# Conditioned transformer block with adapter, attention and GELU MLP, eight batches

A Trainium2 kernel in raw Bass, and a series of changes to it. Each change is traced through the code, then its result is given.

The kernel runs eight batches through a software pipeline written as one instruction stream per engine, each made, after a startup part, of `phase1(i, par_)` and `phase2(i, par_)` calls. While batch i goes through its scores and `ACT.Exp`, batch i+1 gets its row maxima, batch i+2 goes through the adapter and first normalisation, and batches i-1 and i-2 finish attention output and the MLP. At startup the condition-dependent delta weights stream through the three slots of `ring` as 16 chunks, followed by `wf1`, `wf2` and `wo`; `ring` and `arena` are then reused for activations. The projections and the MLP use high and low F32R parts of each operand, and eight PSUM banks are shared by name. All order between engines comes from semaphores; startup waits mostly name their counts directly, and per-batch targets are computed by `nth(b, n, k)`, that is n counts per batch plus k.

## The inputs

The reference program's inputs, by name, type and shape:

~~~text
x: float32 [8, 256, 256]
cond_256: float32 [8, 64]
fside_BxS_0: float32 [8, 256]
L0_cond_Wd: float32 [128, 256]
L0_cond_bd: float32 [128]
L0_cond_Wu: float32 [256, 128]
L0_cond_bu: float32 [256]
L0_cond_Wdd: float32 [32768, 64]
L0_cond_bdd: float32 [32768]
L0_cond_Wdu: float32 [32768, 64]
L0_cond_bdu: float32 [32768]
L1_cond_W_t1: float32 [256, 64]
L1_cond_b_t1: float32 [256]
L1_cond_W_t2: float32 [256, 256]
L1_cond_b_t2: float32 [256]
L1_cond_W_c: float32 [1536, 256]
L1_cond_b_c: float32 [1536]
L1_cond_W_qkv: float32 [768, 256]
L1_cond_b_qkv: float32 [768]
L1_cond_W_o: float32 [256, 256]
L1_cond_b_o: float32 [256]
L1_cond_W_f1: float32 [1024, 256]
L1_cond_b_f1: float32 [1024]
L1_cond_W_f2: float32 [256, 1024]
L1_cond_b_f2: float32 [256]
~~~

## The kernel

This version passes the check below. Parts that the changes do not touch are left out, as marked.

~~~python
import concourse.bass as bass
from concourse import mybir
from contextlib import ExitStack
FP32 = mybir.dt.float32
F32R = mybir.dt.float32r
ALU = mybir.AluOpType
ACT = mybir.ActivationFunctionType
AX = mybir.AxisListType
B = 8
P = 256
D = 256
BN = 128
HC = 64
NH, DH = 16, 16
F = 1024
KT = D // 128
TT = P // 128
FT = F // 128
EPS = 1e-5
DELTA_SCALE = 0.1
G, HALF, PP = 2, 2, 4
SET = G * HALF
STK = 3 * DH
MROW = 2 * STK
STACK_DMAS = 3 * HALF
HI_PARTS = ((0, 1, 2), (0, 2, 1))
KH = 2
NCHUNK = 16
CHUNK = 2048
RING = 3
C_BD, C_BT1, C_BT2, C_EMB = 0, 1, 3, 5
C_BC = C_EMB + KT * B
C_BQKV = C_BC + 8 * B
C_BF1 = C_BQKV + 6 * B
C_END = C_BF1 + FT * B
T_G1, T_QB, T_KB, T_VB, T_G2, T_F1 = 0, 2, 4, 6, 8, 10
NPAR = 18
NPAR_A = 6
SM_STEPS = NH // 2 * TT
ST_STEPS = NH
SET_STEPS = ST_STEPS // SET
S_BANKS = 3
B_Q, B_K, B_V = 1, 2, 0
M0, M1 = 3, 4
VAL = 5
X, Y = 6, 7
F1_BANKS = (Y, X, Y, X)
def build(nc, x_tok, x_feat, cols_in, hbd_in, ident_in, base_in, small_w, wc_in, wqkv_in, wf1_in, wdelta_in,
          wf2_in, wo_in, rows_in, bcrow_in, out):
    ctx = ExitStack()
    with ctx:
        def sb(name, shape, dt=FP32):
            return ctx.enter_context(nc.sbuf_tensor(name, shape, dt))
        def sem(name):
            return ctx.enter_context(nc.semaphore(name))
        wqkv = [sb(f"wqkv_{p}", [128, KT, 3 * D], F32R) for p in ("hi", "lo")]
        wo = [sb(f"wo_{p}", [128, KT, D], F32R) for p in ("hi", "lo")]
        wf1 = [sb(f"wf1_{p}", [128, KT, F], F32R) for p in ("hi", "lo")]
        wf2 = [sb(f"wf2_{p}", [128, FT, D], F32R) for p in ("hi", "lo")]
        k_stack = [sb(f"k_stack{i}", [128, PP, G, P], F32R) for i in range(2)]
        q_stack = [sb(f"q_stack{i}", [128, HALF, PP, G, P], F32R) for i in range(2)]
        ring = sb("ring", [128, RING, CHUNK])
        probs = [ring[:, i, :].rearrange("p (j t q) -> p j t q", j=PP, t=TT) for i in range(2)]
        gelu_f = ring[:, 0, :].rearrange("p (f n) -> p f n", f=FT)
        a2y, h2T_f = [ring[:, 2, i * 512:(i + 1) * 512].rearrange("p (k n) -> p k n", k=KT) for i in (2, 3)]
        x2 = [ring[:, 2, i * 512:(i + 1) * 512].rearrange("p (t n) -> p t n", t=TT) for i in range(2)]
        g_hi = sb("g_hi", [128, FT, P], F32R)
        g_lo = sb("g_lo", [128, FT, P], F32R)
        qk_parts = g_hi[:, :, :].rearrange("p (w h g) n -> p w h g n", w=2, h=2)
        arena = sb("arena", [128, 6656])
        wc = arena[:, 0:3072].rearrange("p (k n) -> p k n", k=KT)
        wqkv_f = arena[:, 3072:4608].rearrange("p (k n) -> p k n", k=KT)
        wt1 = arena[0:HC, 4608:4864]
        wt2 = arena[:, 4864:5376].rearrange("p (k n) -> p k n", k=KT)
        cond_t = arena[0:HC, 5376:5376 + B]
        wf1_f = ring[:, NCHUNK % RING, :].rearrange("p (k n) -> p k n", k=KT)
        def tile(at):
            return arena[:, at:at + 512].rearrange("p (t n) -> p t n", t=2)
        x_in = [tile(0), tile(512)]
        h1T_f = tile(1024)
        xT = tile(1536)
        h1 = tile(2048)
        h2 = tile(2560)
        o_tok = tile(3072)
        a12 = [tile(3584), tile(4096)]
        v_aug = [arena[:, 4608 + i * 1024:5632 + i * 1024].rearrange("p (t h n) -> p t h n", t=TT, h=NH)
                 for i in range(2)]
        o_aug = sb("o_aug", [128, SET, P])
        dtmp = o_aug[:, :, :].rearrange("p (i s) n -> p i (s n)", i=2)
        w_ad = sb("w_ad", [128, B, 2 * D])
        base = sb("base", [128, 1024])
        downT = base[:, 512:768]
        wd_cur = base[:, 768:1024].rearrange("p (k n) -> p k n", k=KT)
        a1bo = base[:, 0:256]
        a2bf2 = base[:, 256:512]
        h1T = [sb(f"h1T_{p}", [128, KT, P], F32R) for p in ("hi", "lo")]
        h2T = [sb(f"h2T_{p}", [128, KT, P], F32R) for p in ("hi", "lo")]
        oT = [sb(f"oT_{p}", [128, KT, P], F32R) for p in ("hi", "lo")]
        ident = sb("ident", [128, 128])
        hbd = sb("hbd", [128, KH, 32])
        cols = sb("cols", [128, C_END])
        rows = sb("rows", [128, 3, D])
        par = sb("par", [128, B, NPAR])
        par_a = sb("par_a", [128, NPAR_A])
        par_t = [sb(f"par_t{i}", [128, NPAR - NPAR_A]) for i in range(2)]
# ... lines 106 to 124 left out
        PS = ctx.enter_context(nc.psum_tensor("PS", [128, 8, 512], FP32))
        def bank(n):
            return PS[:, n, :]
        qk_scr = nc.dram_tensor("qk_scr", (2, 128, 3, G * P), FP32).ap()
        a_scr = nc.dram_tensor("a_scr", (B, 2 * D), FP32).ap()
        x1_scr = nc.dram_tensor("x1_scr", (B, P, D), FP32).ap()
# ... lines 131 to 135 left out
        (delta_done, delta_copied, deltaT_done, delta_ready) = map(sem, (
            "delta_done", "delta_copied", "deltaT_done", "delta_ready"))
        (pe_cond, act_cond, dve_cond, w_hi, w_lo, init_done, pool_init, ones_set) = map(sem, (
            "pe_cond", "act_cond", "dve_cond", "w_hi", "w_lo", "init_done", "pool_init",
            "ones_set"))
        (xb_ready, wd_ready, pa_ready, pt_ready, down_done, relu_ready, up_done, x1_ready, st1_ready, rs1_ready,
         h1_ready, h1tr_done, h1T_hi, h1T_lo, q_done, q_hi, q_lo, k_done, k_hi, k_lo, v_done, v_ready) = map(sem, (
            "xb_ready", "wd_ready", "pa_ready", "pt_ready", "down_done", "relu_ready", "up_done", "x1_ready",
            "st1_ready", "rs1_ready", "h1_ready", "h1tr_done", "h1T_hi", "h1T_lo", "q_done", "q_hi", "q_lo",
            "k_done", "k_hi", "k_lo", "v_done", "v_ready"))
        (q_saved, k_saved, q_stacked, k_stacked, sm_done, sm_read, mtr_done, negmaxT_ready, m_stacked, st_done,
         exp_done, pv_done, o_copied, otr_done, rden_ready, o_ready, ontr_done, oT_hi, oT_lo, wo_done) = map(sem, (
            "q_saved", "k_saved", "q_stacked", "k_stacked", "sm_done", "sm_read", "mtr_done", "negmaxT_ready",
            "m_stacked", "st_done", "exp_done", "pv_done", "o_copied", "otr_done", "rden_ready", "o_ready",
            "ontr_done", "oT_hi", "oT_lo", "wo_done"))
# ... lines 151 to 157 left out
        def nth(b, n, k):
            return b * n + k
        def real(b):
            return not isinstance(b, int) or 0 <= b < B
        def later(b, n=1):
            return not isinstance(b, int) or b >= n
        def one(b):
            return b.unsqueeze(1).to_broadcast([128, TT, D])
        block = ctx.enter_context(nc.Block())
        @block.sync
        def _(sp):
            def load_chunk(n):
                if n >= RING:
                    if n - RING < NCHUNK:
                        sp.wait_ge(delta_done, n - RING + 1)
                src = wdelta_in[n] if n < NCHUNK else (wf1_in, wf2_in, wo_in)[n - NCHUNK]
                sp.dma_start(ring[:, n % RING, 0:src.shape[1]], src).then_inc(ld_ring[n % RING], 16)
            def load_front(b, par_):
                if later(b):
# ... lines 177 to 181 left out
                sp.dma_start(x_in[par_], x_tok[bass.ds(b, 1)].rearrange("o (t p) n -> p (o t) n", p=128))\
                  .then_inc(ld_x, 16)
            def save_x1(b, par_):
                sp.wait_ge(x1_ready, nth(b, 1, 1))
                sp.dma_start(x1_scr[bass.ds(b, 1)].rearrange("o (t p) n -> p (o t) n", p=128), x_in[par_])\
                  .then_inc(x1_saved, 16)
            def store(b, par_):
                sp.wait_ge(x3_ready, nth(b, 1, 1))
                sp.dma_start(out[bass.ds(b, 1)].rearrange("o (t p) n -> p (o t) n", p=128), x2[par_])\
                  .then_inc(stored, 16)
# ... lines 192 to 220 left out
            def phase1(i, par_):
                if real(i + 2):
                    load_front(i + 2, par_)
                if real(i + 1):
                    save_qk(i + 1, 0, q_hi, q_lo, q_saved, q_stacked)
                if real(i):
                    sp.wait_ge(negmaxT_ready, nth(i, 1, 1))
                    sp.dma_start(q_stack[par_][MROW:MROW + 1].rearrange("o a j g n -> o (a j g) n").bitcast(FP32),
                                 negmaxT[:, :].bitcast(FP32)).then_inc(m_stacked, 16)
                if real(i + 1):
                    save_qk(i + 1, 1, k_hi, k_lo, k_saved, k_stacked)
                    stack(i + 1, 0, q_stack[1 - par_], q_saved, q_stacked)
                    stack(i + 1, 1, k_stack[1 - par_], k_saved, k_stacked)
            def phase2(i, par_):
                if real(i - 2):
                    store(i - 2, par_)
                if real(i):
                    load_residual(i, par_)
                if real(i + 2):
                    save_x1(i + 2, par_)
            sp.dma_start(cols[:, :], cols_in).then_inc(ld_const, 16)
            sp.dma_start(hbd[:, :, :], hbd_in).then_inc(ld_const, 16)
            sp.dma_start(arena[:, 4608:5376 + B], small_w).then_inc(ld_small, 16)
            load_chunk(0)
            sp.dma_start(base[:, :], base_in).then_inc(ld_const, 16)
            sp.dma_start(ident[:, :], ident_in).then_inc(ld_const, 16)
            load_chunk(1)
            sp.dma_start(wc, wc_in).then_inc(ld_wc, 16)
            sp.dma_start(a_sb[:, :], bcrow_in).then_inc(ld_wc, 16)
            load_chunk(2)
            sp.dma_start(wqkv_f, wqkv_in).then_inc(ld_wqkv, 16)
            for n in range(3, 8):
                load_chunk(n)
            sp.dma_start(rows[:, :, :], rows_in).then_inc(ld_rows, 16)
            for n in range(8, NCHUNK):
                load_chunk(n)
                if n == 9:
                    sp.wait_ge(pe_cond, 4)
                    load_front(0, 0)
                if n == 13:
                    load_front(1, 1)
            for n in range(NCHUNK, NCHUNK + 3):
                load_chunk(n)
            sp.wait_ge(dve_cond, 3)
            sp.dma_start(a_scr, a_sb[:, :]).then_inc(a_saved, 16)
            save_x1(0, 0)
            save_x1(1, 1)
            save_qk(0, 0, q_hi, q_lo, q_saved, q_stacked)
            save_qk(0, 1, k_hi, k_lo, k_saved, k_stacked)
            sp.wait_ge(pool_init, 5)
            stack(0, 0, q_stack[0], q_saved, q_stacked)
            stack(0, 1, k_stack[0], k_saved, k_stacked)
            load_front(2, 0)
            save_qk(1, 0, q_hi, q_lo, q_saved, q_stacked)
            save_qk(1, 1, k_hi, k_lo, k_saved, k_stacked)
            stack(1, 0, q_stack[1], q_saved, q_stacked)
            stack(1, 1, k_stack[1], k_saved, k_stacked)
            sp.wait_ge(negmaxT_ready, 1)
            sp.dma_start(q_stack[0][MROW:MROW + 1].rearrange("o a j g n -> o (a j g) n").bitcast(FP32),
                         negmaxT[:, :].bitcast(FP32)).then_inc(m_stacked, 16)
            sp.wait_ge(a_saved, 16)
            sp.wait_ge(w_lo, 4)
            phase2(0, 0)
            phase1(1, 1)
            phase2(1, 1)
            with sp.Fori(2, B - 3, 2) as j:
                for u in range(2):
                    phase1(j + u, u)
                    phase2(j + u, u)
            for i in range(B - 2, B + 2):
                phase1(i, i % 2)
                phase2(i, i % 2)
            sp.wait_ge(stored, 16 * B)
        @block.gpsimd
        def _(pool):
            def rstd(b, st_ready, mv, ve, ve_ready, rs, rs_ready):
                pool.wait_ge(st_ready, nth(b, 1, 1))
                pool.tensor_tensor(ve[:, :], mv[:, :, 1], eps[:, :], ALU.add).then_inc(ve_ready, 1)
                pool.wait_ge(ve_ready, nth(b, 1, 1))
                pool.tensor_tensor(rs[:, :], ve[:, :], neghalf[:, :], ALU.pow).then_inc(rs_ready, 1)
            def biased(b, par_):
                pool.wait_ge(ld_x, nth(b, 16, 16))
                pool.tensor_tensor(x_in[par_], x_in[par_], one(rows[:, 0, :]), ALU.add).then_inc(xb_ready, 1)
            def rstd_front(b):
                rstd(b, st1_ready, mv1, ve1, ve1_ready, rs1, rs1_ready)
            def residual(b, par_):
                if later(b):
                    pool.wait_ge(x2b_ready, nth(b, 1, 0))
                pool.wait_ge(ld_a12, nth(b, 16, 16))
                pool.tensor_tensor(a1bo, a12[par_][:, 0, :], rows[:, 1, :], ALU.mult).then_inc(abias_ready, 1)
                pool.tensor_tensor(a2bf2, a12[par_][:, 1, :], rows[:, 2, :], ALU.mult).then_inc(abias_ready, 1)
                pool.wait_ge(ld_x2, nth(b, 16, 16))
                pool.wait_ge(abias_ready, nth(b, 2, 1))
                pool.tensor_tensor(x2[par_], x2[par_], one(a1bo), ALU.add).then_inc(x2base_ready, 1)
            def residual_end(b, par_):
                rstd(b, st2_ready, mv2, ve2, ve2_ready, rs2, rs2_ready)
                pool.wait_ge(h2_ready, nth(b, 1, 1))
                pool.wait_ge(abias_ready, nth(b, 2, 2))
                pool.tensor_tensor(x2[par_], x2[par_], one(a2bf2), ALU.add).then_inc(x2b_ready, 1)
            def mlp_end(c, par_):
                pool.wait_ge(a2y_ready, nth(c, 1, 1))
                pool.wait_ge(x2b_ready, nth(c, 1, 1))
                pool.tensor_tensor(x2[par_], x2[par_], a2y, ALU.add).then_inc(x3_ready, 1)
            def low(b, lo, whole, hi, ready, lo_ready):
                pool.wait_ge(ready, nth(b, 1, 1))
                pool.tensor_tensor(lo[:, :, :], whole, hi[:, :, :].bitcast(FP32), ALU.subtract).then_inc(lo_ready, 1)
            def phase1(i, par_):
                if real(i - 1):
                    residual(i - 1, 1 - par_)
                if real(i + 2):
                    biased(i + 2, par_)
                if real(i - 1):
                    residual_end(i - 1, 1 - par_)
            def phase2(i, par_):
                if real(i - 2):
                    mlp_end(i - 2, par_)
                if real(i - 1):
                    low(i - 1, h2T[1], h2T_f, h2T[0], h2T_f_ready, h2T_lo)
                if real(i + 2):
                    rstd_front(i + 2)
                    low(i + 2, h1T[1], h1T_f, h1T[0], h1T_f_ready, h1T_lo)
            pool.memset(neghalf[:, :], -0.5).then_inc(pool_init, 1)
            pool.memset(scrap[:, :], 0.0).then_inc(pool_init, 1)
            pool.memset(eps[:, :], EPS).then_inc(pool_init, 1)
            for i in range(2):
                pool.memset(q_stack[i][:, :, :, :, :].bitcast(FP32), 0.0).then_inc(pool_init, 1)
            pool.wait_ge(ld_rows, 16)
            pool.wait_ge(pool_init, 5)
            biased(0, 0)
            biased(1, 1)
            rstd_front(0)
            rstd_front(1)
            low(0, h1T[1], h1T_f, h1T[0], h1T_f_ready, h1T_lo)
            low(1, h1T[1], h1T_f, h1T[0], h1T_f_ready, h1T_lo)
            biased(2, 0)
            phase2(0, 0)
# ... lines 357 to 366 left out
        def _(act):
            def relu(b, at):
                act.wait_ge(down_done, nth(b, 1, 1))
                if isinstance(b, int) and b == 1:
                    act.wait_ge(up_done, 1)
                act.activation(downT, PS[:, at, 0:P], ACT.Relu, bias=cols[:, C_BD:C_BD + 1]).then_inc(relu_ready, 1)
            def tiles(out, at, func, column=None, scale=False):
                for f in range(KT):
                    kw = {} if column is None else {"scale" if scale else "bias": column(f)}
                    last = act.activation(out[:, f, :], PS[:, at, f * P:(f + 1) * P], func, **kw)
                return last
            def h1T_high(b, at):
                act.wait_ge(h1tr_done, nth(b, 1, 1))
                act.wait_ge(pa_ready, nth(b, 1, 1))
                for out_, done in ((h1T[0], h1T_hi), (h1T_f, h1T_f_ready)):
                    tiles(out_, at, ACT.Copy, lambda f: par_a[:, T_G1 + f:T_G1 + f + 1], scale=True).then_inc(done, 1)
            def h2T_high(b, par_):
                act.wait_ge(h2tr_done, nth(b, 1, 1))
                for out_, done in ((h2T[0], h2T_hi), (h2T_f, h2T_f_ready)):
                    tiles(out_, Y, ACT.Copy, lambda f: par_t[par_][:, T_G2 - NPAR_A + f:T_G2 - NPAR_A + f + 1],
                          scale=True).then_inc(done, 1)
            def q_high(b):
                act.wait_ge(q_done, nth(b, 1, 1))
                if later(b):
                    act.wait_ge(q_saved, nth(b, 32, 0))
                tiles(qk_parts[:, 0, 0], B_Q, ACT.Identity, lambda f: par_a[:, T_QB + f:T_QB + f + 1]).then_inc(q_hi, 1)
            def k_high(b):
                act.wait_ge(k_done, nth(b, 1, 1))
                if later(b):
                    act.wait_ge(k_saved, nth(b, 32, 0))
                tiles(qk_parts[:, 1, 0], B_K, ACT.Identity, lambda f: par_a[:, T_KB + f:T_KB + f + 1]).then_inc(k_hi, 1)
            def copy_v(b, par_):
                act.wait_ge(v_done, nth(b, 1, 1))
                for t in range(TT):
                    last = act.activation(v_aug[par_][:, t, :, 0:DH],
                                          PS[:, B_V, t * D:(t + 1) * D].rearrange("p (h n) -> p h n", n=DH), ACT.Copy)
                last.then_inc(v_ready, 1)
            def copy_negmax(i):
                act.wait_ge(mtr_done, nth(i, 1, 1))
                if later(i):
                    act.wait_ge(m_stacked, nth(i, 16, 0))
                act.activation(negmaxT[:, :], PS[0:NH, X, 0:P], ACT.Copy).then_inc(negmaxT_ready, 1)
            def copy_o(i, pair_):
                act.wait_ge(pv_done, nth(i, SET, 2 * pair_ + 2))
                act.activation(o_aug[:, 2 * pair_:2 * pair_ + 2, :].rearrange("p s n -> p (s n)"), bank(VAL), ACT.Copy)\
                   .then_inc(o_copied, 1)
            def table(func):
                act.activation(scrap[:, 1:2], scrap[:, 0:1], func)
            def phase1(i, par_):
                b, a, c = i + 1, i - 1, i - 2
                if real(b):
                    q_high(b)
                if real(a):
                    copy_o(a, 1)
                if real(i):
                    copy_negmax(i)
                if real(b):
                    k_high(b)
                    copy_v(b, 1 - par_)
                if real(c):
                    table(ACT.Gelu_apprx_tanh)
                if real(a):
                    act.wait_ge(ontr_done, nth(a, 1, 1))
                    act.wait_ge(pt_ready, nth(a, 1, 1))
                    tiles(oT[0], M0, ACT.Identity, lambda f: par_t[1 - par_][:, f:f + 1]).then_inc(oT_hi, 1)
                if real(c):
                    for m in range(4):
                        act.wait_ge(f1_done, nth(c, 4, m + 1))
                        for f in range(2):
                            col = T_F1 - NPAR_A + 2 * m + f
                            last = act.activation(gelu_f[:, 2 * m + f, :], PS[:, F1_BANKS[m], f * P:(f + 1) * P],
                                                  ACT.Gelu_apprx_tanh, bias=par_t[par_][:, col:col + 1])
                        last.then_inc(gelu_done, 1)
                    if real(i):
                        table(ACT.Exp)
            def phase2(i, par_):
                a, c = i - 1, i - 2
                if not real(i):
                    if real(a):
                        h2T_high(a, 1 - par_)
                    return
                if real(c):
                    act.wait_ge(g_lo_done, nth(c, 4, 4))
                for n in range(ST_STEPS):
                    s, j = n // SET_STEPS, n % SET_STEPS
                    act.wait_ge(st_done, nth(i, ST_STEPS, n + 1))
                    if s >= 2 and j == 0:
                        act.wait_ge(pv_done, nth(i, SET, s - 1))
                    act.activation(probs[s % 2][:, j].rearrange("p t q -> p (t q)"), bank(n % S_BANKS), ACT.Exp,
                                   scale=DH ** -0.5).then_inc(exp_done, 1)
                    if n == 0 and real(i + 2):
                        relu(i + 2, X)
                    if n == 3 and real(a):
                        h2T_high(a, 1 - par_)
                    if n == 11:
                        copy_o(i, 0)
                    if n == 12 and real(i + 2):
                        h1T_high(i + 2, X)
            def copy_delta(n):
                act.wait_ge(delta_done, 2 * n + 2)
                if n >= 2:
                    act.wait_ge(deltaT_done, n - 1)
                act.activation(dtmp[:, n % 2, :], bank(n % 2), ACT.Copy).then_inc(delta_copied, 1)
            def weights_high(n, w):
                act.wait_ge(ld_ring[n % RING], 16 * (n // RING + 1))
                size = w[0].shape[1] * w[0].shape[2]
                act.activation(w[0][:, :, :].rearrange("p k n -> p (k n)"), ring[:, n % RING, 0:size], ACT.Copy)\
                   .then_inc(w_hi, 1)
            act.wait_ge(ld_const, 16 * 4)
            act.wait_ge(pe_cond, 1)
            for f in range(KT):
                last = act.activation(s1[:, f, :], PS[:, M1, f * B:(f + 1) * B], ACT.Silu,
                                      bias=cols[:, C_BT1 + f:C_BT1 + f + 1])
            last.then_inc(act_cond, 1)
            act.wait_ge(dve_cond, 1)
            act.activation(s2[:, :, :], z2[:, :, :], ACT.Silu).then_inc(act_cond, 1)
            copy_delta(0)
            copy_delta(1)
            act.wait_ge(ld_wqkv, 16)
            act.activation(wqkv[0][:, :, :], wqkv_f, ACT.Copy).then_inc(w_hi, 1)
            for n in range(2, NCHUNK // 2):
                copy_delta(n)
                if n == 5:
                    relu(0, X)
            relu(1, Y)
            h1T_high(0, X)
            q_high(0)
            k_high(0)
            copy_v(0, 0)
            h1T_high(1, Y)
            weights_high(NCHUNK, wf1)
            q_high(1)
            k_high(1)
            copy_v(1, 1)
            weights_high(NCHUNK + 1, wf2)
            weights_high(NCHUNK + 2, wo)
            copy_negmax(0)
            act.wait_ge(pool_init, 5)
            act.wait_ge(w_lo, 4)
            phase2(0, 0)
            phase1(1, 1)
            phase2(1, 1)
            with act.Fori(2, B - 3, 2) as j:
                for u in range(2):
                    phase1(j + u, u)
                    phase2(j + u, u)
            for i in range(B - 2, B + 2):
                phase1(i, i % 2)
                phase2(i, i % 2)
        @block.vector
        def _(dve):
            def cut(lo, x, hi):
                return dve.tensor_tensor(lo, x, hi.bitcast(FP32), ALU.subtract)
            def stats(b, x, ready, bn, bn_ready, mv, st_ready):
                dve.wait_ge(ready, nth(b, 1, 1))
                for t in range(TT):
                    last = dve.bn_stats(bn[:, t, :], x[:, t, :])
                last.then_inc(bn_ready, 1)
                dve.wait_ge(init_done, 1)
                dve.wait_ge(bn_ready, nth(b, 1, 1))
                for t in range(TT):
                    last = dve.bn_aggr(mv[:, t, :], bn[:, t, :])
                last.then_inc(st_ready, 1)
            def normalise(b, h, x, mv, rs, rs_ready, h_ready):
                dve.wait_ge(rs_ready, nth(b, 1, 1))
                for t in range(TT):
                    last = dve.tensor_scalar(h[:, t, :], x[:, t, :], mv[:, t, 0:1], rs[:, t:t + 1],
                                             ALU.subtract, ALU.mult)
                last.then_inc(h_ready, 1)
            def low_part(b, hi_ready, lo_ready, lo, hi, at, column, op):
                dve.wait_ge(hi_ready, nth(b, 1, 1))
                for f in range(KT):
                    last = dve.scalar_tensor_tensor(lo[:, f, :], PS[:, at, f * P:(f + 1) * P], column(f),
                                                    hi[:, f, :].bitcast(FP32), op, ALU.subtract)
                last.then_inc(lo_ready, 1)
            def adapter_down(b):
                if later(b):
                    dve.wait_ge(down_done, nth(b, 1, 0))
                dve.tensor_copy(wd_cur, w_ad[:, bass.ds(b, 1), 0:D].rearrange("p o (k n) -> p (o k) n", k=KT))\
                   .then_inc(wd_ready, 1)
            def parameters_a(b):
                if later(b):
                    dve.wait_ge(k_hi, nth(b, 1, 0))
                    dve.wait_ge(k_lo, nth(b, 1, 0))
                dve.tensor_copy(par_a[:, :], par[:, bass.ds(b, 1), 0:NPAR_A].rearrange("p o n -> p (o n)"))\
                   .then_inc(pa_ready, 1)
            def x1_stats(b, par_, at):
                dve.wait_ge(up_done, nth(b, 1, 1))
                dve.wait_ge(xb_ready, nth(b, 1, 1))
                dve.tensor_tensor(x_in[par_], bank(at).rearrange("p (t n) -> p t n", t=TT), x_in[par_], ALU.add)\
                   .then_inc(x1_ready, 1)
                stats(b, x_in[par_], x1_ready, bn1, bns1_ready, mv1, st1_ready)
            def norm1(b, par_):
                if later(b):
                    dve.wait_ge(h1tr_done, nth(b, 1, 0))
                normalise(b, h1, x_in[par_], mv1, rs1, rs1_ready, h1_ready)
            def q_low(b):
                low_part(b, q_hi, q_lo, qk_parts[:, 0, 1], qk_parts[:, 0, 0], B_Q,
                         lambda f: par_a[:, T_QB + f:T_QB + f + 1], ALU.add)
            def k_low(b):
                low_part(b, k_hi, k_lo, qk_parts[:, 1, 1], qk_parts[:, 1, 0], B_K,
                         lambda f: par_a[:, T_KB + f:T_KB + f + 1], ALU.add)
            def o_divided(a, par_):
                dve.wait_ge(otr_done, nth(a, 1, 1))
                o4 = PS[:, M0:M0 + 2, :].rearrange("p t (h n) -> p t h n", n=32)
                dve.reciprocal(rden[:, :, :], o4[:, :, :, DH]).then_inc(rden_ready, 1)
                dve.wait_ge(rden_ready, nth(a, 1, 1))
                for t in range(TT):
                    last = dve.tensor_tensor(o_tok[:, t, :].rearrange("p (h n) -> p h n", n=DH), o4[:, t, :, 0:DH],
                                             rden[:, t, :].unsqueeze(2).to_broadcast([128, NH, DH]), ALU.mult)
                last.then_inc(o_ready, 1)
            def residual(a, par_):
                dve.wait_ge(wo_done, nth(a, 1, 1))
                dve.wait_ge(x2base_ready, nth(a, 1, 1))
                dve.tensor_tensor(h2, bank(M1).rearrange("p (t n) -> p t n", t=TT), one(a12[par_][:, 0, :]), ALU.mult)\
                   .then_inc(a1o_ready, 1)
                dve.wait_ge(a1o_ready, nth(a, 1, 1))
                dve.tensor_tensor(x2[par_], x2[par_], h2, ALU.add).then_inc(x2_ready, 1)
            def gelu_cut(c, m):
                dve.wait_ge(gelu_done, nth(c, 4, m + 1))
                two = slice(2 * m, 2 * m + 2)
                dve.tensor_copy(g_hi[:, two, :], gelu_f[:, two, :]).then_inc(g_hi_done, 1)
                dve.wait_ge(g_hi_done, nth(c, 4, m + 1))
                cut(g_lo[:, two, :], gelu_f[:, two, :], g_hi[:, two, :]).then_inc(g_lo_done, 1)
            def mlp_end(c, par_):
                dve.wait_ge(f2_done, nth(c, 1, 1))
                if later(c):
                    dve.wait_ge(x3_ready, nth(c, 1, 0))
                dve.tensor_tensor(a2y, bank(VAL).rearrange("p (t n) -> p t n", t=TT), one(a12[par_][:, 1, :]), ALU.mult)\
                   .then_inc(a2y_ready, 1)
            def phase1(i, par_):
                b, a, c = i + 1, i - 1, i - 2
                if real(b):
                    q_low(b)
                if real(a):
                    if later(a, 2):
                        dve.wait_ge(gelu_done, nth(a - 1, 4, 0))
                    dve.tensor_copy(par_t[1 - par_][:, :], par[:, bass.ds(a, 1), NPAR_A:NPAR].rearrange("p o n -> p (o n)"))\
                       .then_inc(pt_ready, 1)
                if real(a):
                    o_divided(a, 1 - par_)
                if real(b):
                    k_low(b)
                if real(a):
                    low_part(a, oT_hi, oT_lo, oT[1], oT[0], M0, lambda f: par_t[1 - par_][:, f:f + 1], ALU.add)
                if real(c):
                    if real(b):
                        dve.wait_ge(q_saved, nth(b, 32, 32))
                    gelu_cut(c, 0)
                if real(a):
                    residual(a, 1 - par_)
                if real(c):
                    gelu_cut(c, 1)
                if real(a):
                    stats(a, x2[1 - par_], x2_ready, bn2, bns2_ready, mv2, st2_ready)
                if real(c):
                    if real(b):
                        dve.wait_ge(k_saved, nth(b, 32, 32))
                    gelu_cut(c, 2)
                if real(a):
                    normalise(a, h2, x2[1 - par_], mv2, rs2, rs2_ready, h2_ready)
                if real(c):
                    gelu_cut(c, 3)
                if real(i + 2):
                    adapter_down(i + 2)
                    parameters_a(i + 2)
            def row_max(b, n):
                s, t, j = n // 4, n // 2 % 2, 2 * (n % 2)
                g, half = s // HALF, s % HALF
                at = half * PP * G + j * G + g
                dve.wait_ge(sm_done, nth(b, SM_STEPS, n + 1))
                dve.tensor_reduce(negmax[:, t, at:at + G + 1:G], bank(M0 + n % 2).rearrange("p (j n) -> p j n", j=2),
                                  AX.X, ALU.max, negate=True).then_inc(sm_read, 1)
            def phase2(i, par_):
                a, c = i - 1, i - 2
                if real(c):
                    mlp_end(c, par_)
                for n in range(SM_STEPS):
                    if real(i + 1):
                        row_max(i + 1, n)
                    if n == 4 and real(i + 2):
                        x1_stats(i + 2, par_, X)
                    if n == 6 and real(i + 2):
                        norm1(i + 2, par_)
            for i in range(2):
# ... lines 652 to 670 left out
            def weights_low(n, w):
                size = w[0].shape[1] * w[0].shape[2]
                dve.wait_ge(w_hi, 2 + n - NCHUNK)
                cut(w[1][:, :, :].rearrange("p k n -> p (k n)"), ring[:, n % RING, 0:size],
                    w[0][:, :, :].rearrange("p k n -> p (k n)")).then_inc(w_lo, 1)
            add_delta(0)
# ... lines 677 to 737 left out
        def _(pe):
            def three(out, terms, first=True, last=True, **kw):
                n = len(terms)
                for i, (lhs, rhs) in enumerate(terms):
                    for a, c in ((0, 0), (0, 1), (1, 0)):
                        m = pe.matmul(out, lhs[a], rhs[c], start=first and i == 0 and a == c == 0,
                                      stop=last and i == n - 1 and a == 1, **kw)
                return m
            def pair(x, *at):
                return [p[at] for p in x]
            full = slice(None)
            def down(b, at):
                pe.wait_ge(ld_xT, nth(b, 16, 16))
                pe.wait_ge(wd_ready, nth(b, 1, 1))
                for k in range(KT):
                    m = pe.matmul(PS[:, at, 0:P], wd_cur[:, k, :], xT[:, k, :], start=k == 0, stop=k == KT - 1)
                m.then_inc(down_done, 1)
            def up(b, at):
                pe.wait_ge(relu_ready, nth(b, 1, 1))
                for t in range(TT):
                    m = pe.matmul(PS[:, at, t * D:(t + 1) * D], downT[:, t * 128:(t + 1) * 128],
                                  w_ad[:, bass.ds(b, 1), D:2 * D].rearrange("p o n -> p (o n)"), start=True, stop=True)
                m.then_inc(up_done, 1)
            def transpose4(out, x):
                for f in range(KT):
                    for t in range(TT):
                        m = pe.transpose(out[:, f * P + t * 128:f * P + (t + 1) * 128], x[:, t, f * 128:(f + 1) * 128],
                                         ident[:, :])
                return m
            def h1_transpose(b, at):
                pe.wait_ge(h1_ready, nth(b, 1, 1))
                transpose4(bank(at), h1).then_inc(h1tr_done, 1)
            def h2_transpose(a):
                pe.wait_ge(h2_ready, nth(a, 1, 1))
                transpose4(bank(Y), h2).then_inc(h2tr_done, 1)
            def project_tile(w, at, g):
                c = slice((w * G + g) * 128, (w * G + g + 1) * 128)
                return three(PS[:, at, g * P:(g + 1) * P],
                             [(pair(wqkv, full, k, c), pair(h1T, full, k, full)) for k in range(KT)])
            def project_q():
                project_tile(0, B_Q, 0)
                project_tile(0, B_Q, 1).then_inc(q_done, 1)
            def project_k(between=None):
                project_tile(1, B_K, 0)
                if between is not None:
                    o_transpose(between)
                project_tile(1, B_K, 1).then_inc(k_done, 1)
# ... lines 785 to 790 left out
            def negmax_transpose(i):
                pe.wait_ge(sm_read, nth(i, SM_STEPS, SM_STEPS))
                for t in range(TT):
                    m = pe.transpose(PS[0:NH, X, t * 128:(t + 1) * 128], negmax[:, t, :], ident[:, :])
                m.then_inc(mtr_done, 1)
# ... lines 796 to 802 left out
            def o_back(a):
                pe.wait_ge(o_ready, nth(a, 1, 1))
                transpose4(bank(M0), o_tok).then_inc(ontr_done, 1)
# ... lines 806 to 824 left out
            def mlp_out(c):
                for k in range(FT):
                    if k % 2 == 0:
                        pe.wait_ge(g_lo_done, nth(c, 4, k // 2 + 1))
                    for t in range(TT):
                        col = slice(t * 128, (t + 1) * 128)
                        m = three(PS[:, VAL, t * D:(t + 1) * D],
                                  [(pair((g_hi, g_lo), full, k, col), pair(wf2, full, k, full))],
                                  first=k == 0 and t == 0, last=k == FT - 1, skip_group_check=True)
                m.then_inc(f2_done, 1)
            def max_step(b, par_, n):
                s, t, j = n // 4, n // 2 % 2, 2 * (n % 2)
                g, half = s // HALF, s % HALF
                if n == 0:
                    pe.wait_ge(q_stacked, nth(b, STACK_DMAS * 16, STACK_DMAS * 16))
                    pe.wait_ge(k_stacked, nth(b, STACK_DMAS * 16, STACK_DMAS * 16))
                if n == 1 and later(b, 2):
                    pe.wait_ge(a1o_ready, nth(b - 2, 1, 1))
                if n >= 2:
# ... lines 844 to 870 left out
            def phase1(i, par_):
                b, a, c = i + 1, i - 1, i - 2
                if real(b):
                    pe.wait_ge(h1T_hi, nth(b, 1, 1))
                    pe.wait_ge(h1T_lo, nth(b, 1, 1))
                    pe.wait_ge(exp_done, nth(a, ST_STEPS, ST_STEPS - 2))
                    project_q()
                if real(a):
                    values(a, 1 - par_, SET - 1, 0)
                    values(a, 1 - par_, SET - 1, 1)
                if real(i):
                    negmax_transpose(i)
                if real(b):
                    project_k(between=a)
                    project_v()
                elif real(a):
                    o_transpose(a)
                if real(a):
                    o_back(a)
                if real(c):
                    mlp_in(c, 0)
                if real(c):
                    if real(i):
                        pe.wait_ge(negmaxT_ready, nth(i, 1, 1))
                    mlp_in(c, 1)
                if real(a):
                    project_o(a)
                if real(c):
                    mlp_in(c, 2)
                    mlp_in(c, 3)
                    mlp_out(c)
            def phase2(i, par_):
                a, c = i - 1, i - 2
                if not real(i):
                    if real(a):
                        h2_transpose(a)
                        pe.wait_ge(a2y_ready, nth(c, 1, 1))
                    return
                if real(i + 1):
                    pe.wait_ge(q_lo, nth(i + 1, 1, 1))
                    pe.wait_ge(k_lo, nth(i + 1, 1, 1))
                    pe.wait_ge(v_ready, nth(i + 1, 1, 1))
                pe.wait_ge(m_stacked, nth(i, 16, 16))
                for n in range(ST_STEPS):
                    score_step(i, par_, n)
                    if n == 0 and real(i + 2):
                        down(i + 2, X)
                    if real(i + 1):
                        max_step(i + 1, 1 - par_, n)
                    if n == 2 and real(a):
                        h2_transpose(a)
                    if n == 3 and real(i + 2):
                        up(i + 2, X)
                    if n == 9 and real(i + 2):
                        h1_transpose(i + 2, X)
                    s, t = (n - 5) // SET_STEPS, (n - 5) % SET_STEPS
                    if n >= 5 and t < TT:
                        if n == 5 and real(c):
                            pe.wait_ge(a2y_ready, nth(c, 1, 1))
                        values(i, par_, s, t)
            def delta_chunk(n):
                b2, half = n // 2, n % 2
                pe.wait_ge(ld_ring[n % RING], 16 * (n // RING + 1))
                if half == 0 and b2 >= 2:
                    pe.wait_ge(delta_copied, b2 - 1)
                data = ring[:, n % RING, :].rearrange("p (k j n) -> p k j n", k=KH, j=2)
                for k in range(KH):
                    for j in range(2):
# ... lines 939 to 1027 left out
def kernel(x, cond_256, fside_BxS_0, L0_cond_Wd, L0_cond_bd, L0_cond_Wu, L0_cond_bu, L0_cond_Wdd, L0_cond_bdd,
# ... lines 1029 to 1040 left out
    def by_tile(w):
        return w.reshape(-1, 128, w.shape[1]).transpose(1, 0, 2)
    def column(v, repeat=1):
        return np.repeat(v.reshape(-1, 128).T, repeat, axis=1)
# ... lines 1045 to 1053 left out
    def down_columns(w):
        return w.reshape(BN, KT, 128, -1).transpose(2, 1, 0, 3).reshape(128, 2 * 128, -1)
    def up_columns(w):
        return w.reshape(D, BN, -1).transpose(1, 0, 2)
# ... lines 1058 to 1071 left out
    args = {k: nc.dram_tensor(k, v.shape, mybir.dt.from_np(v.dtype), kind="ExternalInput").ap()
            for k, v in arrays.items()}
    args["out"] = nc.dram_tensor("out", (B, P, D), FP32, kind="ExternalOutput").ap()
# ... lines 1075 to 1078 left out
~~~

## The check

Each version is built for the chip and then run in the instruction-level simulator with its race detector on. The run must end, and the outputs must be finite and agree with the reference within bounds. A version can fail by a data race (a PSUM bank conflict among them), a semaphore race, a deadlock, NaN or inf, wrong values, a read of memory that it has not written, or a refusal by the build. The simulator fills memory that was never written with NaN and refuses most reads of bytes that still belong to an earlier tile.

## Change 1, to the kernel above

~~~diff
--- before.py
+++ after.py
@@ -423,8 +423,6 @@
                 if real(b):
                     k_high(b)
                     copy_v(b, 1 - par_)
-                if real(c):
-                    table(ACT.Gelu_apprx_tanh)
                 if real(a):
                     act.wait_ge(ontr_done, nth(a, 1, 1))
                     act.wait_ge(pt_ready, nth(a, 1, 1))
@@ -437,8 +435,6 @@
                             last = act.activation(gelu_f[:, 2 * m + f, :], PS[:, F1_BANKS[m], f * P:(f + 1) * P],
                                                   ACT.Gelu_apprx_tanh, bias=par_t[par_][:, col:col + 1])
                         last.then_inc(gelu_done, 1)
-                    if real(i):
-                        table(ACT.Exp)
             def phase2(i, par_):
                 a, c = i - 1, i - 2
                 if not real(i):
@@ -501,7 +497,6 @@
             weights_high(NCHUNK + 1, wf2)
             weights_high(NCHUNK + 2, wo)
             copy_negmax(0)
-            act.wait_ge(pool_init, 5)
             act.wait_ge(w_lo, 4)
             phase2(0, 0)
             phase1(1, 1)
~~~

The change removes both `table` calls from the scalar engine's `phase1` and drops that engine's wait for `pool_init` to reach 5 before its first `phase2`. Two things are to be checked: whether each remaining `ACT.Gelu_apprx_tanh` and `ACT.Exp` activation runs with its own table loaded, and whether no remaining scalar-engine instruction touches memory that the `pool_init` memsets write without another wait ordering it.

After the diff, `phase1` still issues eight `ACT.Gelu_apprx_tanh` activations per batch, two under each of the four `f1_done` waits, and `phase2` issues sixteen `ACT.Exp` activations. `table` was itself an ordinary activation that read `scrap[:, 0:1]` and wrote `scrap[:, 1:2]`, a column that no printed line reads. The Trainium skill's page "ScalarE: Activation LUTs" says that a pass of the compiler back end puts a table load before every activation that needs one. The loads therefore belong to the real GELU and Exp activations, and the deleted calls only chose the moment.

The five `pool_init` increments come from memsets of `neghalf`, `scrap`, `eps` and the two `q_stack` buffers. On the scalar engine only `table` named `scrap`, and no call is left. `neghalf` and `eps` are read by the pool's `rstd`, behind `pool.wait_ge(pool_init, 5)`. `q_stack` is filled by DMAs from SP, behind `sp.wait_ge(pool_init, 5)`; `copy_negmax` writes only `negmaxT`. The dropped wait has no scalar-engine operand left to order.

Verdict: it passes the check.

Result: the version passed the check.

## Change 2, to the kernel above

~~~diff
--- before.py
+++ after.py
@@ -62,7 +62,7 @@
         ring = sb("ring", [128, RING, CHUNK])
         probs = [ring[:, i, :].rearrange("p (j t q) -> p j t q", j=PP, t=TT) for i in range(2)]
         gelu_f = ring[:, 0, :].rearrange("p (f n) -> p f n", f=FT)
-        a2y, h2T_f = [ring[:, 2, i * 512:(i + 1) * 512].rearrange("p (k n) -> p k n", k=KT) for i in (2, 3)]
+        h1T_f, h2T_f = [ring[:, 2, i * 512:(i + 1) * 512].rearrange("p (k n) -> p k n", k=KT) for i in (2, 3)]
         x2 = [ring[:, 2, i * 512:(i + 1) * 512].rearrange("p (t n) -> p t n", t=TT) for i in range(2)]
         g_hi = sb("g_hi", [128, FT, P], F32R)
         g_lo = sb("g_lo", [128, FT, P], F32R)
@@ -77,7 +77,7 @@
         def tile(at):
             return arena[:, at:at + 512].rearrange("p (t n) -> p t n", t=2)
         x_in = [tile(0), tile(512)]
-        h1T_f = tile(1024)
+        a2y = tile(1024)
         xT = tile(1536)
         h1 = tile(2048)
         h2 = tile(2560)
~~~

The change exchanges the storage of two buffers: `h1T_f` moves into the third slot of `ring`, and `a2y` takes the tile at offset 1024 of `arena`. Two things are to be checked: whether the last access to `wc` in `arena` is ordered before `a2y` is first written, and whether the startup writes and reads of `h1T_f` are ordered against every chunk held in that `ring` slot.

`wc` is `arena[:, 0:3072]`, and `a2y` now covers columns 1024 to 1535 of it. Its first write is the vector engine's `mlp_end(0)`, behind `f2_done` at 1, so batch 0 has already passed through the MLP. That batch enters by `load_front(0, 0)`, which follows `sp.wait_ge(pe_cond, 4)`, the wait that already lets `x_in` and `xT` reuse `wc`'s range. This place holds.

Slot 2 of `ring` holds chunks 2, 5, 8, 11, 14 and 17. Chunk 17 is `wf2_in`, 8 × 256 = 2048 columns, the whole slot, and its load waits only for `delta_done` at 15. On the scalar engine `copy_delta(7)` waits for `delta_done` at 16, which covers chunk 14. Then `h1T_high(0, X)` writes `h1T_f` into columns 1024 to 1535 of that slot.

The scalar engine first waits for chunk 17 in `weights_high(NCHUNK + 1, wf2)`, at 16 × 6 = 96, after both startup `h1T_high` calls. The DMA and the activation write the same bytes unordered. A later landing destroys `h1T_f`; an earlier one leaves `wf2` overwritten before it is copied. This is a data race.

Verdict: it fails with a data race.

Result: the version failed with a data race.

~~~text
RaceCondition: Single-core race (core 0)
WRITE(ring) without proper synchronization with prior op WRITE(ring) that updates ld_ring2 to 96, but this WRITE only waited on ld_ring2 >= 80. The prior op is SDMA packets on HWDGE queue of SP (qSPDynamicHW) engines 0,1,2,3,4,5,6,7,8,9,10,11,12,13,14,15 (#30 on engine 0).
Prior Instruction I-99 :  SP DMACopy wait:S[delta_done]>=15 out=[dt.float32@ring_set+4096:[[6144, 128], [1, 2048]]] in=[dt.float32@wf2_in_set:[[2048, 128], [1, 2048]]] queue=qSPDynamicHW mode=Copy oob_is_err=True cce_op=AluOpType.bypass single_packet=False ant_dge_precooked=True  update:S[ld_ring2]+=16
Current Instruction I-651 : ACT Activation out=[dt.float32@ring_set+5120:[[6144, 128], [1, 256]]] in=[dt.float32@PS_set+3072:[[4096, 128], [1, 256]], 0, dt.float32@par_a_set:[[6, 128], [1, 1]], 0] func=ActivationFunctionType.Copy 
~~~

## Change 3, to the kernel above

~~~diff
--- before.py
+++ after.py
@@ -423,8 +423,6 @@
                 if real(b):
                     k_high(b)
                     copy_v(b, 1 - par_)
-                if real(c):
-                    table(ACT.Gelu_apprx_tanh)
                 if real(a):
                     act.wait_ge(ontr_done, nth(a, 1, 1))
                     act.wait_ge(pt_ready, nth(a, 1, 1))
@@ -460,7 +458,7 @@
                         h2T_high(a, 1 - par_)
                     if n == 11:
                         copy_o(i, 0)
-                    if n == 12 and real(i + 2):
+                    if n == 10 and real(i + 2):
                         h1T_high(i + 2, X)
             def copy_delta(n):
                 act.wait_ge(delta_done, 2 * n + 2)
~~~

The change removes the `ACT.Gelu_apprx_tanh` `table` call from the scalar engine's `phase1` and moves `h1T_high` from step 12 to step 10 of `phase2`. Two things are to be checked: whether `h1tr_done` can reach its count without scalar-engine work placed after the moved call, and whether the previous batch's readers of `h1T` and `h1T_f` have finished when `h1T_high` overwrites them.

On the tensor engine `h1_transpose(i + 2, X)` is called at step 9, before `score_step(i, par_, 10)`. The scalar engine's Exp at n = 10 waits for `st_done` at `nth(i, ST_STEPS, 11)`, a count belonging to that later score step. The Trainium skill's page "TensorE: Matmul & The Clock Gate" says that matmuls start and complete in program order, so the transposes have finished when Exp 10 starts. The moved `h1tr_done` wait is already met and asks nothing of `copy_o(i, 0)` or Exp 11 and later.

The readers of batch i+1 are the projections and the pool's `low`. Before `phase2(i)`, the scalar engine has passed `q_done`, `k_done` and `v_done` for i+1 in `q_high`, `k_high` and `copy_v`; for i = 0 the startup calls for batch 1 do this. On the pool, `low` for i+1 precedes `rstd_front(i + 2)`. By the page "GPSIMD Engine Reference", each core finishes its share of one instruction before the next. `rs1_ready` then releases `norm1`, `h1_ready` and the transposes behind `h1tr_done`, so both buffers are free at step 10.

Verdict: it passes the check.

Result: the version passed the check.

## Change 4, to the kernel above

~~~diff
--- before.py
+++ after.py
@@ -393,7 +393,7 @@
             def k_high(b):
                 act.wait_ge(k_done, nth(b, 1, 1))
                 if later(b):
-                    act.wait_ge(k_saved, nth(b, 32, 0))
+                    act.wait_ge(k_saved, nth(b, 48, 0))
                 tiles(qk_parts[:, 1, 0], B_K, ACT.Identity, lambda f: par_a[:, T_KB + f:T_KB + f + 1]).then_inc(k_hi, 1)
             def copy_v(b, par_):
                 act.wait_ge(v_done, nth(b, 1, 1))
@@ -420,6 +420,8 @@
                     copy_o(a, 1)
                 if real(i):
                     copy_negmax(i)
+                if real(c):
+                    table(ACT.Gelu_apprx_tanh)
                 if real(b):
                     k_high(b)
                     copy_v(b, 1 - par_)
~~~

The change makes `k_high` wait for `k_saved` at 48 per earlier batch instead of 32, and adds a `table(ACT.Gelu_apprx_tanh)` call before `k_high` in the scalar engine's `phase1`. Two things are to be checked: whether the added call's accesses to `scrap` are ordered against its other accesses, and whether `k_saved` reaches `nth(b, 48, 0)` from the saves of earlier batches alone.

`table` reads `scrap[:, 0:1]` and writes `scrap[:, 1:2]`. The pool's memset of `scrap` is ordered by `act.wait_ge(pool_init, 5)`, which stands before the first `phase2` and so before every `phase1`. The remaining accesses are other `table` calls on the same engine; they never write column 0, but they write column 1 as the added call does, and the order of those writes is left open here. The added call needs `real(c)`, so i must be at least 2.

`k_high(1)` runs earlier, in the scalar engine's startup, and now waits for `k_saved` at 48. The vector engine's `dve.wait_ge(k_saved, nth(b, 32, 32))`, which releases the shared storage of `g_hi`, counts 32 for one batch's complete saves. Batch 0 therefore brings `k_saved` to 32.

The missing 16 can come only from saving batch 1's K. Its high part is what `k_high(1)` writes and signals as `k_hi` 2. Its low part comes from `k_low(1)`, where `low_part` waits for that same `k_hi` 2. So `k_high(1)` waits for a save of data that it has yet to produce; `k_hi` stays at 1 and the engines deadlock.

Verdict: it deadlocks.

Result: the version deadlocked.

~~~text
DeadlockException: Deadlock detected!
simulate(): machine quiescent with 64 timeline(s) still parked — deadlock:
  core 0 I-1371: parked on SemWait { wait: SyncWait { sync_type: semaphore, id: 148, ant_name: Some("k_hi"), wait_mode: sem_ge_imm, wait_value: Some(2), wait_reg: None }, receive_overhead_ns: 7 }
  core 0 I-1372: parked on DeviceAcquire { device: Engine { engine: DVE, component: WAIT_STAGE }, role: OTHER, parts: DeviceParts { mask: 65535, mode: 0 } }
  core 0 I-1374: parked on DeviceAcquire { device: Engine { engine: DVE, component: WAIT_STAGE }, role: OTHER, parts: DeviceParts { mask: 65535, mode: 0 } }
  core 0 I-1376: parked on DeviceAcquire { device: Engine { engine: DVE, component: WAIT_STAGE }, role: OTHER, parts: DeviceParts { mask: 65535, mode: 0 } }
[cut]
~~~
